# Reordered per-block schedule on the Vector and Tensor engines, and a wider pre-add before the first-layer sum

A Trainium2 kernel in raw Bass, reviewed for correctness before it was run.

## The reference

~~~python
import numpy as np
import jax
import jax.numpy as jnp
def _softmax(x, axis=-1):
    return jax.nn.softmax(x, axis=axis)
def _gelu(x):
    return jax.nn.gelu(x, approximate=True)
def _silu(x):
    return jax.nn.silu(x)
def _sigmoid(x):
    return jax.nn.sigmoid(x)
def _layernorm(x, axis=-1, eps=1e-05):
    m = jnp.mean(x, axis=axis, keepdims=True)
    v = jnp.var(x, axis=axis, keepdims=True)
    return (x - m) / jnp.sqrt(v + eps)
def _scatter_add(tgt, idx, src, axis=0):
    return tgt.at[idx].add(src)
def _segment_sum(src, seg, n):
    return jax.ops.segment_sum(src, seg, n)
kernel_name = 'mk_gnn_resnorm_d1_gnn_r32_1c1727'
def setup_inputs(seed: int=0):
    np.random.seed(seed)
    _w = jnp.asarray
    def _rec_inputs():
        import jax
        import jax.numpy as jnp
        _gk = jax.random.key(seed)
        x = -0.001812 + 1 * jax.random.normal(jax.random.fold_in(_gk, 1), (3125, 32), jnp.float32)
        _s = jax.random.randint(jax.random.fold_in(_gk, 2), (25000,), 0, 3125, jnp.int32)
        _d = jax.random.randint(jax.random.fold_in(_gk, 3), (25000,), 0, 3125, jnp.int32)
        _loop = jnp.arange(3125, dtype=jnp.int32)
        src = jnp.concatenate([_s, _d, _loop])
        dst = jnp.concatenate([_d, _s, _loop])
        _o = jnp.argsort(dst, stable=True)
        src = src[_o]
        dst = dst[_o]
        edge_attr_10 = jax.random.uniform(jax.random.fold_in(_gk, 12), (53125, 10), jnp.float32, 0.0, 0.999998)
        edge_attr_3 = 0.00158508 + 0.999651 * jax.random.normal(jax.random.fold_in(_gk, 13), (53125, 3), jnp.float32)
        edge_weight = jax.random.uniform(jax.random.fold_in(_gk, 14), (53125,), jnp.float32, 0.0, 0.999997)
        return (x, src, dst, edge_attr_10, edge_attr_3, edge_weight)
    x, src, dst, edge_attr_10, edge_attr_3, edge_weight = _rec_inputs()
    def _L0_gnn_setup():
        import jax, jax.numpy as jnp
        import numpy as np
        SQRT3 = 3.0 ** 0.5
        def _mlp(emb, w1, w2):
            h = jax.nn.relu(emb @ w1 / jnp.sqrt(jnp.float32(w1.shape[0])))
            return h @ w2 / jnp.sqrt(jnp.float32(w2.shape[0]))
        key = jax.random.key(seed)
        ks = jax.random.split(key, 10)
        N, E = (10000, 5000)
        x = jax.random.normal(ks[0], (N, 32), jnp.float32)
        edge_src = jax.random.randint(ks[1], (E,), 0, N)
        edge_dst = jax.random.randint(ks[2], (E,), 0, N)
        edge_vec = jax.random.normal(ks[3], (E, 3), jnp.float32)
        emb = jax.random.uniform(ks[4], (E, 10), jnp.float32)
        norm = jax.random.uniform(ks[5], (E,), jnp.float32)
        fc1_w1 = jax.random.normal(ks[6], (10, 16), jnp.float32)
        fc1_w2 = jax.random.normal(ks[7], (16, 512), jnp.float32)
        fc2_w1 = jax.random.normal(ks[8], (10, 16), jnp.float32)
        fc2_w2 = jax.random.normal(ks[9], (16, 384), jnp.float32)
        return dict(x=x, edge_src=edge_src, edge_dst=edge_dst, edge_vec=edge_vec, emb=emb, norm=norm, num_nodes=N, fc1_w1=fc1_w1, fc1_w2=fc1_w2, fc2_w1=fc2_w1, fc2_w2=fc2_w2)
    _L0_gnn_all = _L0_gnn_setup()
    _L0_gnn_in = {k: v for k, v in _L0_gnn_all.items() if k in ('fc1_w1', 'fc1_w2', 'fc2_w1', 'fc2_w2')}
    del _L0_gnn_all
    return {'x': x, 'src': src, 'dst': dst, 'edge_attr_10': edge_attr_10, 'edge_attr_3': edge_attr_3, 'edge_weight': edge_weight, 'L0_gnn_fc1_w1': _L0_gnn_in['fc1_w1'], 'L0_gnn_fc1_w2': _L0_gnn_in['fc1_w2'], 'L0_gnn_fc2_w1': _L0_gnn_in['fc2_w1'], 'L0_gnn_fc2_w2': _L0_gnn_in['fc2_w2']}
def reference(x, src, dst, edge_attr_10, edge_attr_3, edge_weight, L0_gnn_fc1_w1, L0_gnn_fc1_w2, L0_gnn_fc2_w1, L0_gnn_fc2_w2):
    import jax
    import jax.numpy as jnp
    def _L0_gnn_ref(x, edge_src, edge_dst, edge_vec, emb, norm, num_nodes, fc1_w1, fc1_w2, fc2_w1, fc2_w2):
        import jax, jax.numpy as jnp
        import numpy as np
        SQRT3 = 3.0 ** 0.5
        def _mlp(emb, w1, w2):
            h = jax.nn.relu(emb @ w1 / jnp.sqrt(jnp.float32(w1.shape[0])))
            return h @ w2 / jnp.sqrt(jnp.float32(w2.shape[0]))
        E = edge_vec.shape[0]
        r = edge_vec / jnp.linalg.norm(edge_vec, axis=1, keepdims=True)
        sh1 = SQRT3 * r
        xs, xd = (x[edge_src], x[edge_dst])
        s1 = jnp.concatenate([xs[:, :8], xd[:, :8]], axis=1)
        v1 = jnp.concatenate([xs[:, 8:].reshape(E, 8, 3), xd[:, 8:].reshape(E, 8, 3)], axis=1)
        w = _mlp(emb, fc1_w1, fc1_w2)
        Wss = w[:, 0:128].reshape(E, 16, 8)
        Wvv = w[:, 128:256].reshape(E, 16, 8)
        Wsv = w[:, 256:384].reshape(E, 16, 8)
        Wvs = w[:, 384:512].reshape(E, 16, 8)
        a1 = 1.0 / jnp.sqrt(32.0)
        vdot1 = jnp.einsum('euk,ek->eu', v1, sh1) / SQRT3
        s_t = a1 * (jnp.einsum('eu,euw->ew', s1, Wss) + jnp.einsum('eu,euw->ew', vdot1, Wvv))
        v_t = a1 * (jnp.einsum('eu,euw->ew', s1, Wsv)[:, :, None] * sh1[:, None, :] + jnp.einsum('euk,euw->ewk', v1, Wvs))
        w2 = _mlp(emb, fc2_w1, fc2_w2)
        Ass = w2[:, 0:64].reshape(E, 8, 8)
        Avv = w2[:, 64:128].reshape(E, 8, 8)
        Bss = w2[:, 128:192].reshape(E, 8, 8)
        Bvv = w2[:, 192:256].reshape(E, 8, 8)
        Csv = w2[:, 256:320].reshape(E, 8, 8)
        Cvs = w2[:, 320:384].reshape(E, 8, 8)
        a2 = 1.0 / jnp.sqrt(16.0)
        vdot2 = jnp.einsum('euk,ek->eu', v_t, sh1) / SQRT3
        scal = a2 * (jnp.einsum('eu,euw->ew', s_t, Ass) + jnp.einsum('eu,euw->ew', vdot2, Avv))
        gates = a2 * (jnp.einsum('eu,euw->ew', s_t, Bss) + jnp.einsum('eu,euw->ew', vdot2, Bvv))
        vecs = a2 * (jnp.einsum('eu,euw->ew', s_t, Csv)[:, :, None] * sh1[:, None, :] + jnp.einsum('euk,euw->ewk', v_t, Cvs))
        edge_out = jnp.concatenate([jnp.tanh(scal), (vecs * jnp.tanh(gates)[:, :, None]).reshape(E, 24)], axis=1)
        edge_out = edge_out * norm[:, None]
        return jax.ops.segment_sum(edge_out, edge_dst, num_segments=num_nodes)
    x = _layernorm(x + _L0_gnn_ref(x, src, dst, edge_attr_3, edge_attr_10, edge_weight, 3125, L0_gnn_fc1_w1, L0_gnn_fc1_w2, L0_gnn_fc2_w1, L0_gnn_fc2_w2), axis=-1)
    return x
_drawn_inputs = setup_inputs
def setup_inputs(seed=0):
    import zlib
    import numpy as np
    out = dict(_drawn_inputs(seed))
    spreads = {}
    factors = {}
    for name, (base, spread) in spreads.items():
        noise = np.random.default_rng([zlib.crc32(name.encode()), seed]).standard_normal(out[name].shape)
        drawn = base * np.exp(spread * noise) if base else spread * noise
        out[name] = jnp.asarray(drawn.astype(out[name].dtype))
    for name, factor in factors.items():
        out[name] = (out[name] * factor).astype(out[name].dtype)
    return out
~~~

## The kernel before

This version passed the check below.

Parts that the change does not touch are left out, as marked.

~~~python
import math
from contextlib import ExitStack
import concourse.bass as bass
from concourse import mybir
F32 = mybir.dt.float32
BF16 = mybir.dt.bfloat16
I32 = mybir.dt.int32
ALU = mybir.AluOpType
ACT = mybir.ActivationFunctionType
AX = mybir.AxisListType
N = 3125
E = 53125
D = 32
P = 125
T = 5
BE = P * T
NB = E // BE
J = 16
W = 8
V1 = 16
V2 = 8
K1 = 6
K2 = 8
C1 = 4 * V1 * W
C2 = 6 * V2 * W
WIN = 64
HALF1 = 2
KS1 = K1 - 1
KS2 = K2 - 2
SLOTS = ((0, 0), (0, 1), (0, 2), (1, 0), (1, 1), (2, 0))
S = len(SLOTS)
NT = N // P
RING = 4
GROUPS = (((0, 2, 0), (2, 2, 2), (4, 1, 0)), ((0, 2, 2), (2, 2, 0), (4, 1, 2)))
NG = len(GROUPS[0])
SQRT3 = math.sqrt(3.0)
EPS = 1e-5
class Block:
    def __init__(self, turn, c):
        self.turn, self.c = turn, c
    def __add__(self, d):
        return Block(self.turn, self.c + d)
    def times(self, k, plus=0):
        if isinstance(self.turn, int):
            return k * (RING * self.turn + self.c) + plus
        return self.turn * (RING * k) + (k * self.c + plus)
    def turns(self, k, plus=0):
        return self.turn * k + (k * (self.c // RING) + plus)
    def pairs(self, k, plus=0):
        return self.turn * (RING // 2 * k) + (k * (self.c // 2) + plus)
    @property
    def known(self):
        return self.c if isinstance(self.turn, int) else min(max(self.c, RING), NB - RING)
    @property
    def real(self):
        return 0 <= self.c < NB or not isinstance(self.turn, int)
def program(nc, x, src, dst, emb, vec, weight, w11, w12, w21, w22, out):
    ctx = ExitStack()
    with ctx:
        def sb(name, shape, dt=F32):
            return ctx.enter_context(nc.sbuf_tensor(name, shape, dt))
        def sem(name):
            return ctx.enter_context(nc.semaphore(name))
        ident = sb("ident", [128, 128])
        iota_i = sb("iota_i", [P, P], I32)
        iota = sb("iota", [P, P])
        ones = sb("ones", [P, 1])
        slot_mask = sb("slot_mask", [S * J, 4])
        w2f = sb("w2f", [S * J, C1 + C2])
        w2part = [sb(f"w2part{n}", [S * J, C1 + C2], BF16) for n in range(3)]
        w2s = sb("w2s", [S * J, C1 + C2], BF16)
        w1bd = sb("w1bd", [T * 10, T, 2, J])
        ident_h = sb("ident_h", [P, P], BF16)
        rank_i = sb("rank_i", [WIN, 1], I32)
        rank = sb("rank", [WIN, 1])
        no_rows = sb("no_rows", [WIN, D])
        dst_b = sb("dst_b", [NB, BE], I32)
        dstf_b = sb("dstf_b", [NB, BE])
        wgt_b = sb("wgt_b", [NB, BE])
        n2_b = sb("n2_b", [NB, BE])
        nrm_b = sb("nrm_b", [NB, BE])
        inv_b = sb("inv_b", [NB, BE])
        place_b = sb("place_b", [NB, BE])
        ext = sb("ext", [NB, 4])
        misfits = sb("misfits", [1, 1], I32)
        bases = sb("bases", [1, NB], I32)
        geo_dram = nc.dram_tensor("geo_dram", (E, 5), F32, kind="Internal").ap()
        place_dram = nc.dram_tensor("place_dram", (E,), F32, kind="Internal").ap()
        x_dram = nc.dram_tensor("x_dram", (N + WIN, D), F32, kind="Internal").ap()
        src_r = [sb(f"src{n}", [P, T], I32) for n in range(RING)]
        dst_r = [sb(f"dst{n}", [P, T], I32) for n in range(RING)]
        emb_r = [sb(f"emb{n}", [P, T * 10]) for n in range(RING)]
        geo_r = [sb(f"geo{n}", [P, T, 5]) for n in range(RING)]
        x_r = [sb(f"x{n}", [P, T, 2, D]) for n in range(RING)]
        h_r = [sb(f"h{n}", [P, T, 2, J]) for n in range(2)]
        hp_r = [sb(f"hp{n}", [P, 2, T, S, J], BF16) for n in range(2)]
        ht_r = [[sb(f"ht{k}_{n}", [S * J, T * P], BF16) for n in range(2)] for k in range(2)]
        f1_r = [sb(f"f1_{n}", [P, T, K1, V1]) for n in range(2)]
        f2_r = [sb(f"f2_{n}", [P, T, K2, V2]) for n in range(2)]
        embt_r = [sb(f"embt{n}", [T * 10, P]) for n in range(2)]
        p1_r = [sb(f"p1_{n}", [P, T, K1, V1, W]) for n in range(2)]
        p2_r = [sb(f"p2_{n}", [P, T, K2, V2, W]) for n in range(2)]
        vec_b = p2_r[1][0:NB].rearrange("p t k u w -> p (t k u w)")[:, 0:3 * BE].rearrange("p (e k) -> p e k", k=3)
        geo_b = p1_r[1][0:NB].rearrange("p t k u w -> p (t k u w)")[:, 0:5 * BE].rearrange("p (e k) -> p e k", k=5)
        th_r = [sb(f"th{n}", [P, T, 2, W]) for n in range(2)]
        eo_r = [sb(f"eo{n}", [P, T, W + D]) for n in range(2)]
        oh_r = [sb(f"oh{n}", [P, T, WIN]) for n in range(2)]
        far = sb("far", [P, T, WIN])
        place_r = [sb(f"place{n}", [WIN, BE]) for n in range(2)]
        window_r = [sb(f"window{n}", [WIN, D]) for n in range(2)]
        far_t = sb("far_t", [WIN, T, P])
        oht_r = [sb(f"oht{n}", [WIN, T, P]) for n in range(2)]
        tmp1 = sb("tmp1", [P, T, 3, V1])
        tmp5 = sb("tmp5", [P, T, V1])
        tmp2 = sb("tmp2", [P, T, 3, W])
        tmp3 = sb("tmp3", [P, T, 3, W])
        tmp4 = sb("tmp4", [P, T, 3, W])
        acc = sb("acc", [D, N + WIN])
        eo_all = sb("eo_all", [P, NB, T * D])
        eo_s = sb("eo_s", [P, T, D])
        dst_all = sb("dst_all", [P, NB, T], I32)
        dst_w = sb("dst_w", [P, T])
        oh_w = sb("oh_w", [P, T, P])
        xn = sb("xn", [P, NT, D])
        yn = sb("yn", [P, NT, D])
        st = sb("st", [P, 6, NT])
        ps = ctx.enter_context(nc.psum_tensor("ps", [128, 8, 512], F32))
        embt_ps = ps[0:T * 10, 6, 0:P]
        h_ps = ps[0:P, 6, 128:128 + T * 2 * J]
        rows_ps = ps[0:P, 6, 288:288 + T * D].rearrange("p (t d) -> p t d", t=T)
        ht_ps = ps[0:S * J, 7, :].bitcast(BF16)[:, 0:T * (P + 1)].rearrange("r (t e) -> r t e", t=T)[:, :, 0:P]
        node_ps = ps[0:D, 7, 384:384 + WIN]
        sum1 = ps[0:P, 4, 0:T * KS1 * W].rearrange("p (t g w) -> p t g w", t=T, g=KS1)
        sum2 = ps[0:P, 5, 0:T * KS2 * W].rearrange("p (t g w) -> p t g w", t=T, g=KS2)
        w1_loaded = sem("w1_loaded")
        w2_loaded = sem("w2_loaded")
        bases_loaded = sem("bases_loaded")
        nodes_loaded = sem("nodes_loaded")
        vec_loaded = sem("vec_loaded")
        dst_loaded = sem("dst_loaded")
        weight_loaded = sem("weight_loaded")
        pool_consts = sem("pool_consts")
        zeroed = sem("zeroed")
        iota_ready = sem("iota_ready")
        ident_ready = sem("ident_ready")
        geo_copied = sem("geo_copied")
        w2_scaled = sem("w2_scaled")
# ... lines 148 to 214 left out
        HEAD = 5
        TURNS = (NB - 2 - HEAD) // RING
# ... lines 217 to 318 left out
        def _(pool):
# ... lines 320 to 350 left out
            def f1_make(b):
# ... lines 352 to 358 left out
                nc.gpsimd.tensor_tensor(f1[:, :, 0, :], tmp5[:], tmp1[:, :, 2, :], ALU.add).then_inc(f1_made, 1)
            def h_rest(b, part):
                pool.wait_ge(part_ready[part], b.times(1, 1))
                slot = [n for n, (k, _) in enumerate(SLOTS) if k == part][0]
                h = h_r[b.c % 2][:]
                nc.gpsimd.tensor_tensor(h, h, hp_r[b.c % 2][:, :, :, slot, :].rearrange("p k t j -> p t k j"),
# ... lines 365 to 391 left out
        def _(act):
# ... lines 393 to 404 left out
            def f1_copies(b):
# ... lines 406 to 408 left out
                if b.known >= 2:
                    act.wait_ge(p1_done, b.times(2 * NG, -2 * NG))
                xs = x_r[n][:]
                for k, of in ((1, xs[:, :, :, 0:8]), (2, xs[:, :, :, 0:8])) + tuple(
# ... lines 413 to 426 left out
            def f2_copies(b):
                if b.known >= 2:
                    act.wait_ge(p2_done, b.times(2 * NG, -2 * NG))
                act.wait_ge(sum1_done, b.times(1, 1))
                nc.scalar.copy(f2_r[b.c % 2][:, :, 2:5, :],
# ... lines 432 to 437 left out
            def hidden(b):
# ... lines 439 to 441 left out
                nc.scalar.activation(h_r[b.c % 2][:].rearrange("p t n j -> p (t n j)"), h_ps, ACT.Relu,
                                     scale=1.0 / math.sqrt(10.0)).then_inc(h_ready, 1)
            def h_part(b, part):
                slots = [n for n, (k, _) in enumerate(SLOTS) if k == part]
                if part == 0:
                    act.wait_ge(h_ready, b.times(1, 1))
                    if b.known >= 2:
                        act.wait_ge(ht_done[1], b.times(1, -1))
                else:
                    act.wait_ge(rest_ready, b.times(2, part))
                hp, h = hp_r[b.c % 2], h_r[b.c % 2]
                for k in range(2):
                    last = nc.scalar.copy(hp[:, k, :, slots[0]:slots[-1] + 1, :],
                                          h[:, :, k, :].unsqueeze(2).to_broadcast([P, T, len(slots), J]))
                last.then_inc(part_ready[part], 1)
            def ht_copy(b, k):
                if b.known >= 2:
                    act.wait_ge((w1_done, w2_done)[k], b.times(NG, -NG))
                act.wait_ge(ht_done[k], b.times(1, 1))
                nc.scalar.copy(ht_r[k][b.c % 2][:].rearrange("r (t e) -> r t e", t=T), ht_ps).then_inc(ht_copied[k], 1)
# ... lines 462 to 522 left out
        def _(dve):
# ... lines 524 to 544 left out
            link(nc.vector.tensor_reduce(ext[:, 1:2], place_b[:], AX.X, ALU.min))
            link(nc.vector.tensor_scalar(ext[:, 0:1], ext[:, 0:1], 0.0, None, ALU.is_gt))
            link(nc.vector.tensor_scalar(ext[:, 1:2], ext[:, 1:2], 1.0 - WIN, None, ALU.is_lt))
            nc.vector.tensor_tensor(ext[:, 2:3], ext[:, 0:1], ext[:, 1:2], ALU.add).then_inc(misfit_parts, 1)
            dve.wait_ge(misfit_sum, 1)
            nc.vector.tensor_copy(misfits[:], ps[0:1, 5, 0:1]).then_inc(misfits_ready, 1)
            dve.wait_ge(norm_ready, 1)
            link(nc.vector.reciprocal(inv_b[:], nrm_b[:]))
            link(nc.vector.tensor_tensor(dstf_b[:], n2_b[:], inv_b[:], ALU.mult))
            link(nc.vector.tensor_tensor(dstf_b[:], dstf_b[:], inv_b[:], ALU.mult))
            link(nc.vector.tensor_scalar(dstf_b[:], dstf_b[:], -0.5, 1.5, ALU.mult, ALU.add))
            link(nc.vector.tensor_tensor(inv_b[:], inv_b[:], dstf_b[:], ALU.mult))
            dve.wait_ge(geo_copied, 2)
            nc.vector.tensor_tensor(geo_b[:, :, 0:3], vec_b, inv_b[:].unsqueeze(2).to_broadcast([NB, BE, 3]),
                                    ALU.mult).then_inc(geo_ready, 1)
            for n in range(2):
                dve.wait_ge(w2_part, n + 1)
                nc.vector.tensor_tensor(w2f[:], w2f[:], w2part[n][:], ALU.subtract).then_inc(w2_rest, 1)
            link(nc.vector.tensor_scalar(w2s[:], w2part[0][:], slot_mask[:, 0:1], None, ALU.mult))
            dve.wait_ge(w2_part, 3)
            for n in (1, 2):
                last = nc.vector.scalar_tensor_tensor(out=w2s[:], in0=w2part[n][:], scalar=slot_mask[:, n:n + 1],
                                                      in1=w2s[:], op0=ALU.mult, op1=ALU.add)
                if n == 1:
                    link(last)
            last.then_inc(w2_ready, 1)
            nc.vector.memset(acc[:], 0.0)
            def f2_make(b, part):
                f2, dirs = f2_r[b.c % 2], directions(b, W)
                if part == 0:
                    dve.wait_ge(f2_copied, b.times(1, 1))
                    nc.vector.tensor_tensor(tmp2[:], sum1[:, :, 1:2, :].to_broadcast([P, T, 3, W]), dirs,
                                            ALU.mult).then_inc(f2_step, 1)
                elif part == 1:
                    dve.wait_ge(f2_step, b.times(5, 1))
                    nc.vector.tensor_tensor(f2[:, :, 5:8, :], tmp2[:], sum1[:, :, 2:5, :], ALU.add).then_inc(f2_step, 1)
                elif part == 2:
                    dve.wait_ge(f2_step, b.times(5, 2))
                    nc.vector.tensor_tensor(tmp3[:], f2[:, :, 5:8, :], dirs, ALU.mult).then_inc(f2_step, 1)
                else:
                    dve.wait_ge(f2_step, b.times(5, 3))
                    for k in range(2):
                        nc.vector.tensor_reduce(f2[:, :, k, :], tmp3[:].rearrange("p t k u -> p t u k"), AX.X,
                                                ALU.add).then_inc(f2_step, 1)
            def times(wps, f, p):
                _, t, k, u, w = p.shape
                k_w = wps.shape[2]
                if k_w == k:
                    return nc.vector.tensor_tensor(p.rearrange("p t k u w -> p t (k u) w"),
                                                   wps.rearrange("p t k (u w) -> p t (k u) w", w=w),
                                                   f.rearrange("p t k u -> p t (k u)").unsqueeze(3).to_broadcast([P, t, k * u, w]),
                                                   ALU.mult)
                return nc.vector.tensor_tensor(p, wps.rearrange("p t k (u w) -> p t k u w", w=w).to_broadcast([P, t, k, u, w]),
                                               f.unsqueeze(4).to_broadcast([P, t, k, u, w]), ALU.mult)
            def products1(b, first, end):
                f1, p1 = f1_r[b.c % 2], p1_r[b.c % 2]
                dve.wait_ge(f1_made, b.times(1, 1))
                if b.known >= 2 and first == 0:
                    dve.wait_ge(sum1_done, b.times(1, -1))
                for n in range(first, end):
                    t, tiles, bank = GROUPS[0][n]
                    wps = ps[0:P, bank:bank + tiles, :].rearrange("p t (g v) -> p t g v", g=4)
                    dve.wait_ge(w1_done, b.times(NG, n + 1))
                    times(wps[:, :, 0:3], f1[:, t:t + tiles, 0:3], p1[:, t:t + tiles, 0:3]).then_inc(p1_done, 1)
                    times(wps[:, :, 3:4], f1[:, t:t + tiles, 3:6], p1[:, t:t + tiles, 3:6]).then_inc(p1_done, 1)
            def fold1(b):
                p1 = p1_r[b.c % 2]
                dve.wait_ge(p1_done, b.times(2 * NG, 2 * NG))
                vv, ss = (p1[:, :, k].rearrange("p t u w -> p t (u w)") for k in (0, 1))
                nc.vector.tensor_tensor(ss, ss, vv, ALU.add).then_inc(fold1_done, 1)
            def halve1(b):
                p1 = p1_r[b.c % 2]
                dve.wait_ge(fold1_done, b.times(1, 1))
                lo, hi = (p1[:, :, 1:K1, a:a + HALF1, :].rearrange("p t k u w -> p t k (u w)") for a in (0, V1 - HALF1))
                nc.vector.tensor_tensor(lo, lo, hi, ALU.add).then_inc(half1_done, 1)
            def products2(b, first, end):
                f2, p2 = f2_r[b.c % 2], p2_r[b.c % 2]
                if first == 0:
                    dve.wait_ge(f2_step, b.times(5, 5))
                    if b.known >= 2:
                        dve.wait_ge(sum2_done, b.times(1, -1))
                for n in range(first, end):
                    t, tiles, bank = GROUPS[1][n]
                    wps = ps[0:P, bank:bank + tiles, 0:C2].rearrange("p t (g v) -> p t g v", g=6)
                    dve.wait_ge(w2_done, b.times(NG, n + 1))
                    times(wps[:, :, 0:5], f2[:, t:t + tiles, 0:5], p2[:, t:t + tiles, 0:5]).then_inc(p2_done, 1)
                    times(wps[:, :, 5:6], f2[:, t:t + tiles, 5:8], p2[:, t:t + tiles, 5:8]).then_inc(p2_done, 1)
            def fold2(b):
                p2 = p2_r[b.c % 2]
                dve.wait_ge(p2_done, b.times(2 * NG, 2 * NG))
                vv, ss = (p2[:, :, k:k + 2].rearrange("p t k u w -> p t (k u w)") for k in (0, 2))
                nc.vector.tensor_tensor(ss, ss, vv, ALU.add).then_inc(fold2_done, 1)
            def output(b, part):
                eo, geo = eo_r[b.c % 2], geo_r[b.c % RING]
                if part == 0:
                    dve.wait_ge(tanh_done, b.times(1, 1))
                    nc.vector.tensor_tensor(tmp4[:], sum2[:, :, 2:3, :].to_broadcast([P, T, 3, W]), directions(b, W),
                                            ALU.mult).then_inc(out_step, 1)
                elif part == 1:
                    dve.wait_ge(out_step, b.times(3, 1))
                    nc.vector.tensor_tensor(tmp4[:], tmp4[:], sum2[:, :, 3:6, :], ALU.add).then_inc(out_step, 1)
                elif part == 2:
                    if b.known >= 2:
                        dve.wait_ge(node_done, b.times(1, -1))
                        dve.wait_ge(eo_kept[b.c % 2], b.pairs(16))
                    nc.vector.tensor_tensor(eo[:, :, 0:2 * W], th_r[b.c % 2][:].rearrange("p t k w -> p t (k w)"),
                                            geo[:, :, 4:5].to_broadcast([P, T, 2 * W]), ALU.mult).then_inc(out_step, 1)
                else:
                    dve.wait_ge(out_step, b.times(3, 3))
                    nc.vector.tensor_tensor(eo[:, :, 2 * W:].rearrange("p t (u k) -> p t k u", k=3), tmp4[:],
                                            eo[:, :, 0:W].unsqueeze(2).to_broadcast([P, T, 3, W]), ALU.mult).then_inc(eo_done, 1)
            def accumulate(b):
                base = dve.value_load(bases[0:1, bass.ds(b.times(1), 1)], min_val=0, max_val=N - 1)
                dve.wait_ge(node_done, b.times(1, 1))
                if b.known >= 1:
                    dve.wait_ge(acc_done, b.times(1))
                nodes = acc[:, bass.ds(base, WIN)]
                nc.vector.tensor_tensor(nodes, nodes, node_ps, ALU.add).then_inc(acc_done, 1)
            def step(b):
                if b.real:
                    products1(b, 0, 2)
                if (b + -3).real:
                    accumulate(b + -3)
                if b.real:
                    products1(b, 2, NG)
                if (b + -1).real:
                    f2_make(b + -1, 0)
                if b.real:
                    fold1(b)
                if (b + -1).real:
                    f2_make(b + -1, 1)
                if b.real:
                    halve1(b)
                if (b + -1).real:
                    f2_make(b + -1, 2)
                if (b + -1).real:
                    f2_make(b + -1, 3)
                if (b + -2).real:
                    output(b + -2, 0)
                if (b + -1).real:
                    products2(b + -1, 0, 1)
                if (b + -2).real:
                    output(b + -2, 1)
                if (b + -1).real:
                    products2(b + -1, 1, NG)
                if (b + -2).real:
                    output(b + -2, 2)
                if (b + -1).real:
                    fold2(b + -1)
                if (b + -2).real:
                    output(b + -2, 3)
            step(Block(0, -2))
            step(Block(0, -1))
            dve.wait_ge(bases_loaded, 16)
            steps(dve, step, 3)
            flag = dve.value_load(misfits[0:1, 0:1], min_val=0, max_val=2 * NB)
            with dve.If(flag):
                dve.wait_ge(fb_loaded, 16)
                dve.wait_ge(acc_done, NB)
                nc.vector.memset(acc[:], 0.0).then_inc(fb_step, 1)
                dve.wait_ge(fb_step, 1)
                with dve.Fori(0, NB) as i:
                    nc.vector.tensor_copy(dst_w[:], dst_all[:, bass.ds(i, 1), :].rearrange("p b t -> p (b t)")).then_inc(fb_step, 1)
                    nc.vector.tensor_copy(eo_s[:].rearrange("p t d -> p (t d)"),
                                          eo_all[:, bass.ds(i, 1), :].rearrange("p b n -> p (b n)")).then_inc(fb_step, 1)
                    dve.wait_ge(fb_step, i * (2 + 2 * NT) + 3)
                    dve.sem_inc(fb_turn, 1)
                    with dve.Fori(0, NT) as m:
                        nc.vector.tensor_tensor(oh_w[:], iota[:].unsqueeze(1).to_broadcast([P, T, P]),
                                                dst_w[:].unsqueeze(2).to_broadcast([P, T, P]), ALU.is_equal).then_inc(fb_oh, 1)
                        dve.wait_ge(fb_oh, i * NT + m + 1)
                        nc.vector.tensor_scalar(dst_w[:], dst_w[:], -float(P), None, ALU.add).then_inc(fb_step, 1)
                        dve.wait_ge(fb_mm, i * NT + m + 1)
                        nodes = acc[:, bass.ds(m * P, P)]
                        nc.vector.tensor_tensor(nodes, nodes, ps[0:D, 0, 0:P], ALU.add).then_inc(fb_step, 1)
                        dve.wait_ge(fb_step, i * (2 + 2 * NT) + m * 2 + 5)
                nc.vector.engine_nop().then_inc(sums_ready, 1)
            with dve.Else():
                dve.wait_ge(acc_done, NB)
                nc.vector.engine_nop().then_inc(sums_ready, 1)
            turned = [0]
            def chain(ins):
                turned[0] += 1
                ins.then_inc(ln_step, 1)
                dve.wait_ge(ln_step, turned[0])
            def wide(a):
                return a.unsqueeze(2).to_broadcast([P, NT, D])
            dve.wait_ge(nodes_loaded, 16)
            dve.wait_ge(nodes_turned, 1)
            chain(nc.vector.tensor_tensor(yn[:].rearrange("p m d -> p (m d)"), xn[:].rearrange("p m d -> p (m d)"),
                                          ps[0:P].rearrange("p b c -> p (b c)")[:, 0:NT * D], ALU.add))
            chain(nc.vector.tensor_reduce(st[:, 0, :], yn[:], AX.X, ALU.add))
            chain(nc.vector.tensor_scalar(st[:, 0, :], st[:, 0, :], 1.0 / D, None, ALU.mult))
            chain(nc.vector.tensor_tensor(yn[:], yn[:], wide(st[:, 0, :]), ALU.subtract))
            chain(nc.vector.tensor_tensor(xn[:], yn[:], yn[:], ALU.mult))
            chain(nc.vector.tensor_reduce(st[:, 5, :], xn[:], AX.X, ALU.add))
            nc.vector.tensor_scalar(st[:, 1, :], st[:, 5, :], 1.0 / D, EPS, ALU.mult, ALU.add).then_inc(var_ready, 1)
            dve.wait_ge(std_ready, 1)
            chain(nc.vector.reciprocal(st[:, 3, :], st[:, 2, :]))
            chain(nc.vector.tensor_tensor(st[:, 4, :], st[:, 3, :], st[:, 1, :], ALU.mult))
            chain(nc.vector.tensor_tensor(st[:, 4, :], st[:, 4, :], st[:, 3, :], ALU.mult))
            chain(nc.vector.tensor_scalar(st[:, 4, :], st[:, 4, :], -0.5, 1.5, ALU.mult, ALU.add))
            chain(nc.vector.tensor_tensor(st[:, 3, :], st[:, 3, :], st[:, 4, :], ALU.mult))
            nc.vector.tensor_tensor(yn[:], yn[:], wide(st[:, 3, :]), ALU.mult).then_inc(y_ready, 1)
        @block.tensor
        def _(pe):
            idn = ident[0:P, 0:P]
            pe.wait_ge(pool_consts, 5)
            def ht(b, k):
                pe.wait_ge(part_ready[2], b.times(1, 1))
                if k == 1:
                    pe.wait_ge(ht_copied[0], b.times(1, 1))
                elif b.known >= 1:
                    pe.wait_ge(ht_copied[1], b.times(1))
                if k == 0 and b.known >= 4:
                    pe.wait_ge(acc_done, b.times(1, -3))
                for t in range(T):
                    last = nc.tensor.transpose(ht_ps[:, t, :],
                                               hp_r[b.c % 2][:, k, t].rearrange("p s j -> p (s j)"), ident_h[:])
                last.then_inc(ht_done[k], 1)
            def w(b, k, n):
                if n == 0:
                    pe.wait_ge(ht_copied[k], b.times(1, 1))
                    if k == 0 and b.known == 0:
                        pe.wait_ge(w2_ready, 1)
                if k == 0 and n < 2 and b.known == 1:
                    pe.wait_ge(p1_done, 2 * NG)
                if n == 2:
                    pe.wait_ge((p1_done, p2_done)[k], b.times(2 * NG, 2))
                elif k == 0 and b.known >= 2:
                    pe.wait_ge(p2_done, b.times(2 * NG, 2 * (n + 2 - 2 * NG)))
                elif k == 1 and n == 0:
                    pe.wait_ge(p1_done, min_block(b + 1, 2 * NG, 4))
                elif k == 1:
                    pe.wait_ge(p1_done, min_block(b + 1, 2 * NG, 6))
                t, tiles, bank = GROUPS[k][n]
                cols = slice(0, C1) if k == 0 else slice(C1, C1 + C2)
                for i in range(tiles):
                    last = nc.tensor.matmul(ps[0:P, bank + i, 0:cols.stop - cols.start],
                                            ht_r[k][b.c % 2][:, P * (t + i):P * (t + i) + P], w2s[:, cols],
                                            start=True, stop=True)
                last.then_inc((w1_done, w2_done)[k], 1)
            def min_block(b, k, plus):
                return k * NB if isinstance(b.turn, int) and b.c >= NB else b.times(k, plus)
            def sums(u, left, p, dest):
                return nc.tensor.matmul(dest, idn, p[:, :, :, u, :], start=(u == 0), stop=(u == left - 1))
            def sum_1(b, u):
                left = V1 - HALF1
                if u == 0:
                    pe.wait_ge(half1_done, b.times(1, 1))
                    if b.known >= 1:
                        pe.wait_ge(f2_step, b.times(5, -3))
                last = sums(u, left, p1_r[b.c % 2][:, :, 1:K1], sum1)
                if u == left - 1:
                    last.then_inc(sum1_done, 1)
            def sum_2(b, u):
                if u == 0:
                    pe.wait_ge(fold2_done, b.times(1, 1))
                    if b.known == 0:
                        pe.wait_ge(misfits_ready, 1)
                    if b.known >= 1:
                        pe.wait_ge(out_step, b.times(3, -1))
                last = sums(u, V2, p2_r[b.c % 2][:, :, 2:K2], sum2)
                if u == V2 - 1:
                    last.then_inc(sum2_done, 1)
            def over_nodes(b):
                pe.wait_ge(oh_done, b.times(1, 1))
                pe.wait_ge(ht_copied[1], min_block(b + 3, 1, 1))
                pe.wait_ge(eo_done, b.times(1, 1))
                for t in range(T):
                    last = nc.tensor.matmul(node_ps, eo_r[b.c % 2][:, t, W:W + D], oh_r[b.c % 2][:, t, :],
                                            start=(t == 0), stop=(t == T - 1))
                last.then_inc(node_done, 1)
            def embt(b):
                n = b.c % RING
                pe.wait_ge(emb_loaded[n], b.turns(16, 16))
                if b.known >= 1:
                    pe.wait_ge(h_ready, b.times(1))
                nc.tensor.matmul(embt_ps, emb_r[n][:], idn, start=True, stop=True).then_inc(embt_done, 1)
            def rows(b):
                pe.wait_ge(window_loaded[b.c % 2], b.pairs(32, 32))
                pe.wait_ge(oht_done, b.times(1, 1))
                for t in range(T):
                    last = nc.tensor.matmul(rows_ps[:, t, :], oht_r[b.c % 2][:, t, :], window_r[b.c % 2][:],
                                            start=True, stop=True)
                last.then_inc(rows_done, 1)
            def first_layer(b):
                pe.wait_ge(embt_copied, b.times(1, 1))
                pe.wait_ge(rows_copied, b.times(1, 1))
                if b.known == 0:
                    pe.wait_ge(w1_loaded, 16 * 2 * T)
                nc.tensor.matmul(h_ps, embt_r[b.c % 2][:], w1bd[:].rearrange("r t n j -> r (t n j)"),
                                 start=True, stop=True).then_inc(h_done, 1)
            def step(b):
                def part(which, lo, hi):
                    if which == 1 and b.real:
                        for u in range(lo, hi):
                            sum_1(b, u)
                    if which == 2 and (b + -2).real:
                        for u in range(lo, hi):
                            sum_2(b + -2, u)
                if (b + 2).real:
                    embt(b + 2)
                    rows(b + 2)
                if (b + -3).real:
                    over_nodes(b + -3)
                part(2, 0, 2)
                if b.real:
                    w(b, 0, 2)
                part(2, 2, 4)
                if (b + 2).real:
                    first_layer(b + 2)
                if (b + -1).real:
                    w(b + -1, 1, 0)
                part(2, 4, 6)
                if (b + 1).real:
                    ht(b + 1, 0)
                part(2, 6, 8)
                if (b + -1).real:
                    w(b + -1, 1, 1)
                part(1, 0, 3)
                if (b + 1).real:
                    ht(b + 1, 1)
                part(1, 3, 6)
                if (b + -1).real:
                    w(b + -1, 1, 2)
                part(1, 6, 8)
                if (b + 1).real:
                    w(b + 1, 0, 0)
                part(1, 8, 11)
                if (b + 1).real:
                    w(b + 1, 0, 1)
                part(1, 11, V1 - HALF1)
            pe.wait_ge(misfit_parts, 1)
            nc.tensor.matmul(ps[0:1, 5, 0:1], ext[:, 2:3], ones[0:NB, :], start=True, stop=True).then_inc(misfit_sum, 1)
            step(Block(0, -2))
            pe.wait_ge(ident_ready, 1)
            step(Block(0, -1))
            steps(pe, step, 3)
            flag = pe.value_load(misfits[0:1, 0:1], min_val=0, max_val=2 * NB)
            with pe.If(flag):
                with pe.Fori(0, NB) as i:
                    with pe.Fori(0, NT) as m:
                        pe.wait_ge(fb_oh, i * NT + m + 1)
                        for t in range(T):
                            last = nc.tensor.matmul(ps[0:D, 0, 0:P], eo_s[:, t, :], oh_w[:, t, :],
                                                    start=(t == 0), stop=(t == T - 1))
                        last.then_inc(fb_mm, 1)
            with pe.Else():
                pe.nop()
            pe.wait_ge(sums_ready, 1)
            for m in range(NT):
                b, at = divmod(m * D, 512)
                last = nc.tensor.transpose(ps[0:P, b, at:at + D], acc[:, m:N:NT], ident[0:D, 0:D])
            last.then_inc(nodes_turned, 1)
def kernel(x, src, dst, edge_attr_10, edge_attr_3, edge_weight,
           L0_gnn_fc1_w1, L0_gnn_fc1_w2, L0_gnn_fc2_w1, L0_gnn_fc2_w2):
    import numpy as np
    import concourse.bacc as bacc
    from concourse.bass_utils import run_bass_kernel_spmd
    nc = bacc.Bacc("TRN2", target_bir_lowering=False, num_devices=1)
    given = {"x": x, "src": src, "dst": dst, "emb": edge_attr_10, "vec": edge_attr_3, "weight": edge_weight,
             "w11": L0_gnn_fc1_w1, "w12": L0_gnn_fc1_w2, "w21": L0_gnn_fc2_w1, "w22": L0_gnn_fc2_w2}
    arrays, args = {}, {}
    for name, a in given.items():
        a = np.ascontiguousarray(a)
        arrays[f"in_{name}"] = a
        args[name] = nc.dram_tensor(f"in_{name}", a.shape, mybir.dt.from_np(a.dtype), kind="ExternalInput").ap()
    args["out"] = nc.dram_tensor("out_y", (N, D), F32, kind="ExternalOutput").ap()
    program(nc, **args)
    r = run_bass_kernel_spmd(nc, [arrays], core_ids=[0])
    return r.results[0]["out_y"]
~~~

## The change

The change shifts work between the engines of a software-pipelined GNN edge kernel. The Vector engine now adds three of the sixteen input channels pairwise in `halve1`, so the Tensor engine's identity-matmul sum takes 13 steps instead of 14. All of a block's first-layer products now run together, with the first step of the previous block's `f2_make` straight behind them and the node accumulation after that. The Tensor engine correspondingly issues the last first-layer weight group before the node matmul of the older block, and runs the first four `sum_2` steps as one stretch.

~~~diff
--- before.py
+++ after.py
@@ -23,9 +23,9 @@
 K2 = 8
 C1 = 4 * V1 * W
 C2 = 6 * V2 * W
 WIN = 64
-HALF1 = 2
+HALF1 = 3
 KS1 = K1 - 1
 KS2 = K2 - 2
 SLOTS = ((0, 0), (0, 1), (0, 2), (1, 0), (1, 1), (2, 0))
 S = len(SLOTS)
@@ -661,15 +661,13 @@
                 nodes = acc[:, bass.ds(base, WIN)]
                 nc.vector.tensor_tensor(nodes, nodes, node_ps, ALU.add).then_inc(acc_done, 1)
             def step(b):
                 if b.real:
-                    products1(b, 0, 2)
+                    products1(b, 0, NG)
+                if (b + -1).real:
+                    f2_make(b + -1, 0)
                 if (b + -3).real:
                     accumulate(b + -3)
-                if b.real:
-                    products1(b, 2, NG)
-                if (b + -1).real:
-                    f2_make(b + -1, 0)
                 if b.real:
                     fold1(b)
                 if (b + -1).real:
                     f2_make(b + -1, 1)
@@ -845,14 +843,13 @@
                             sum_2(b + -2, u)
                 if (b + 2).real:
                     embt(b + 2)
                     rows(b + 2)
+                if b.real:
+                    w(b, 0, 2)
                 if (b + -3).real:
                     over_nodes(b + -3)
-                part(2, 0, 2)
-                if b.real:
-                    w(b, 0, 2)
-                part(2, 2, 4)
+                part(2, 0, 4)
                 if (b + 2).real:
                     first_layer(b + 2)
                 if (b + -1).real:
                     w(b + -1, 1, 0)
~~~

## The check

The check is the build for the chip, then a run in the instruction-level simulator with its race detector on. The run must end, and the outputs must be finite and agree with the reference within bounds. The ways it can end:

A. it passes
B. a data race: two accesses to the same memory (SBUF, PSUM or DRAM) that nothing orders, a PSUM bank conflict among them
C. a semaphore race: a wait that different increments can meet, or an increment or clear that is not ordered with a wait and can change what the wait sees
D. deadlock or hang: instructions wait on each other for ever, whether the build finds the cycle, the simulator stops, or the run times out
E. NaN or inf turns up in an output or on the way
F. wrong values: finite, but they differ from the reference by more than the check allows
G. a read of memory that was never written or still holds another tile's data, or an access out of bounds
H. the build refuses the kernel: no space, an operand or instruction that the hardware rules do not allow, or a check of the builder such as low-precision accumulation
I. the chip stops the program with an error

## The review, before the run

**HALF1 = 3.** `halve1` adds channels 13:16 into 0:3. The slices are disjoint, and `(u w)` merges to 24 contiguous elements. `sum_1` uses `left = V1 - HALF1 = 13`, and the parts 0-3, 3-6, 6-8, 8-11 and 11-13 cover u = 0..12 once. `stop` and `sum1_done` fall on u = 12, which the last part reaches. Channels 13..15 are already folded in. Only the rounding order changes.

`sum_1` waits `half1_done`, `halve1` waits `fold1_done`, and `fold1` waits for all six `p1_done` increments. Reuse of `p1_r` is still held by `sum1_done` at `b.times(1, -1)`. Safe.

**PSUM banks 0-3.** `w(b,0,2)` writes bank 0 earlier in Tensor order. It still waits `p1_done >= 6b+2`, so both reads of group 0 have ended. `products1(b,1)` meanwhile reads banks 2 and 3.
- `w(b-1,1,0)` waits 6b+4 before taking banks 2 and 3; `w(b-1,1,1)` waits 6b+6 before banks 0 and 1.
- `w(b+1,0,0)` and `w(b+1,0,1)` wait `p2_done` 6b-2 and 6b.
- The order of `w1_done` increments is unchanged. None of these waits relied on `over_nodes` or `sum_2` coming first.

**Bank 7 (`ht_ps` and `node_ps`).** This is the bank affected by moving `accumulate`.
- `over_nodes(b-3)` waits `ht_copied[1]` for block b, so ScalarE has left the bank.
- `ht(b+1,0)` waits `acc_done >= b-2`, which includes `accumulate(b-3)`. The guard `b.known >= 4` first applies when block 0 is accumulated.
- The next `over_nodes` comes behind that transpose.
- At the tail there is no `ht`. There `over_nodes(b)` waits `eo_done` for b, and `output(b,3)` follows `accumulate(b-1)` in the Vector queue.
- The five node matmuls remain contiguous, so no other `start` clears their bits.

**Banks 4 and 5.** `f2_make(b-1,0)` reads `sum1` after `f2_copied`. `sum_1(b,0)` waits `f2_step >= 5b-3`, both Vector reads of block b-1. `sum_2(b-2,0)` waits `out_step` and `fold2_done`, as before.

**Cycles.** `products1(b,2)` needs `w(b,0,2)`, whose own wait is only for `products1(b,0)`. That needs `f1_made(b)`, the first weight group from Tensor step b-1, and `sum1_done` for b-2. None needs the moved node matmul. `over_nodes(b-3)` then needs `eo_done(b-3)` from Vector step b-1.

A new edge is `f2_make(b-1,0)` before `accumulate(b-3)`. Now `ht(b+1,0)` waits, through `acc_done`, on ScalarE's `f2_copies(b-1)`. The visible waits of `f2_copies(b-1)` are `sum1_done(b-1)`, raised at the end of Tensor step b-1, and `p2_done` through block b-3. Both are earlier.

A hang would need ScalarE to place `ht_copy(b+1,0)` or the tanh of b-2 before `f2_copies(b-1)`. That step order is left out. In Tensor order `sum1_done(b-1)` precedes both of their inputs, so the natural ScalarE order is safe. This deserves the least trust.

A cycle through `oh_r` reuse would need Pool or ScalarE to build `oh(b-1)` before block b's f1 work. `oh(b-1)` would wait for `node_done(b-3)`, now behind `products1(b,0)`. Such an early one-hot is unlikely, since `over_nodes` consumes it two steps later.

**Start and end.** At step 0, `w(0,0,2)` precedes `w(1,0,0)`, whose wait `p1_done >= 6` is met by block 0. Step 3 first accumulates, after `f2_make(2,0)`. At the tail `min_block` caps waits at totals, and `real` drops the same calls as before.

**Vector-only buffers.** `tmp2` is rewritten only after the previous block's `f2_make` part 1. `acc` updates still chain through `acc_done`. Operand shapes remain valid and no new memory is read.

Chances: A 86%, B 4%, C 1%, D 6%, E 0.5%, F 1%, G 0.5%, H 0.5%, I 0.5%.

Forecast: A

## The result

The version passed the check.

## An earlier try

An earlier version of this change deadlocked:

~~~text
DeadlockException: Deadlock detected!
simulate(): machine quiescent with 23 timeline(s) still parked — deadlock:
  core 0 I-118: parked on SemWait { wait: SyncWait { sync_type: semaphore, id: 118, ant_name: Some("geo_ready"), wait_mode: sem_ge_imm, wait_value: Some(1), wait_reg: None }, receive_overhead_ns: 0 }
  core 0 I-1715: parked on SemWait { wait: SyncWait { sync_type: semaphore, id: 160, ant_name: Some("rest_ready"), wait_mode: sem_ge_imm, wait_value: Some(1), wait_reg: None }, receive_overhead_ns: 8 }
  core 0 I-1716: parked on DeviceAcquire { device: Engine { engine: Activation, component: WAIT_STAGE }, role: OTHER, parts: DeviceParts { mask: 65535, mode: 0 } }
  core 0 I-1718: parked on DeviceAcquire { device: Engine { engine: Activation, component: WAIT_STAGE }, role: OTHER, parts: DeviceParts { mask: 65535, mode: 0 } }
  core 0 I-1719: parked on DeviceAcquire { device: Engine { engine: Activation, component: WAIT_STAGE }, role: OTHER, parts: DeviceParts { mask: 65535, mode: 0 } }
  core 0 I-1720: parked on DeviceAcquire { device: Engine { engine: Activation, component: WAIT_STAGE }, role: OTHER, parts: DeviceParts { mask: 65535, mode: 0 } }
[cut]
~~~

From that version to this one:

~~~diff
--- before.py
+++ after.py
@@ -18,19 +18,19 @@
 J = 16
 W = 8
 V1 = 16
 V2 = 8
 K1 = 6
 K2 = 8
 C1 = 4 * V1 * W
 C2 = 6 * V2 * W
 WIN = 64
-HALF1 = 4
+HALF1 = 3
 KS1 = K1 - 1
 KS2 = K2 - 2
 SLOTS = ((0, 0), (0, 1), (0, 2), (1, 0), (1, 1), (2, 0))
 S = len(SLOTS)
 NT = N // P
 RING = 4
 GROUPS = (((0, 2, 0), (2, 2, 2), (4, 1, 0)), ((0, 2, 2), (2, 2, 0), (4, 1, 2)))
 NG = len(GROUPS[0])
 SQRT3 = math.sqrt(3.0)
@@ -866,18 +866,20 @@
                 if (b + -1).real:
                     w(b + -1, 1, 2)
                 part(1, 6, 8)
                 if (b + 1).real:
                     w(b + 1, 0, 0)
                 part(1, 8, 11)
                 if (b + 1).real:
                     w(b + 1, 0, 1)
                 part(1, 11, V1 - HALF1)
+            pe.wait_ge(misfit_parts, 1)
+            nc.tensor.matmul(ps[0:1, 5, 0:1], ext[:, 2:3], ones[0:NB, :], start=True, stop=True).then_inc(misfit_sum, 1)
             step(Block(0, -2))
             pe.wait_ge(ident_ready, 1)
             step(Block(0, -1))
             steps(pe, step, 3)
             flag = pe.value_load(misfits[0:1, 0:1], min_val=0, max_val=2 * NB)
             with pe.If(flag):
                 with pe.Fori(0, NB) as i:
                     with pe.Fori(0, NT) as m:
                         pe.wait_ge(fb_oh, i * NT + m + 1)
~~~

## Which parts matter

Each of these was run through the same check:

- the change without its part at lines 27 to 27 (from `HALF1 = 2`) of the kernel before: passed the check
- the change without its part at lines 665 to 671 (from `products1(b, 0, 2)`) of the kernel before: passed the check
- the change without its part at lines 849 to 854 (from `if (b + -3).real:`) of the kernel before: passed the check

## Why

The version passed. It reorders work inside two in-order queues, so each moved piece must still find its producer ahead of whatever waits on it.

**First-layer products against the last weight group.** `products1(b, 0, NG)` now runs all three groups in one stretch, and its third group waits `w1_done` >= 3b+3. Tensor raises that in `w(b, 0, 2)`, which waits `p1_done` >= 6b+2. The first group's two increments meet that wait. A slip would be to put `w(b, 0, 2)` behind `ht(b+1, 0)`. That transpose waits for `accumulate(b-3)`, which now stands behind `products1(b, 0, NG)` in the Vector queue, and the two queues would wait on each other. Not run.

**Bank 7.** `ht_ps` and `node_ps` use disjoint columns but share the bank and partitions 0 to 31.
- `ht(b+1, 0)` waits `pe.wait_ge(acc_done, b.times(1, -3))`. For block b+1 that is b-2, the count after `accumulate(b-3)`.
- `over_nodes(b-3)` waits `pe.wait_ge(ht_copied[1], min_block(b + 3, 1, 1))`, which is b+1 copies, through block b.
- When the transposes have stopped, `eo_done` takes over. `output(b, 3)` stands behind `accumulate(b-1)` in the Vector queue.

Dropping the `acc_done` wait could let a transpose write the bank while Vector reads `node_ps`. Not run.

**The new edge through `f2_make(b-1, 0)`.** It now stands before `accumulate(b-3)`, so `ht(b+1, 0)` also depends on `f2_copied` of block b-1. `f2_copies(b-1)` waits `sum1_done` >= b, raised at the end of Tensor step b-1. It also waits `p2_done` >= 6(b-2), which is block b-3. Both producers come earlier than the transpose. The rest of `f2_copies` and ScalarE's own step order are left out above. The pass shows that it closes no cycle.

**The wider pre-add.** With `HALF1 = 3`, `halve1` folds channels 13:16 into 0:3. `sum_1` runs u = 0..12, and its last range `part(1, 11, V1 - HALF1)` reaches u = 12, where `sum1_done` is raised. The fixed ranges bound this constant. At 6, `left` is 10, yet `part(1, 8, 11)` would still issue u = 10 after the signal, a channel already folded in. Not run.

**The earlier try.** It differed in two places: `HALF1 = 4`, and no `misfit_sum` matmul at the head of the Tensor program. In Vector order, `dve.wait_ge(misfit_sum, 1)` comes before the multiply that raises `geo_ready`. In that try's Tensor program, nothing printed raises `misfit_sum` before `step(Block(0, -2))` or later. Vector would stop there, and everything behind `geo_ready` with it. The log agrees: I-118 is parked on `geo_ready` >= 1, and ScalarE on `rest_ready` >= 1.

The log is cut and does not print the wait on `misfit_sum`. `HALF1 = 4` with the matmul present was not run, but its counts close: twelve steps, ending at u = 11. The restored matmul is therefore the difference that explains the hang.

**Runs with a part left out.** Each passed: the old `HALF1`, the old Vector order, and the old Tensor order. So neither reordering depends on the other, and neither depends on the constant.

The evidence gives no times. It does not show whether the schedule is faster, nor which left-out ScalarE and Pool lines lie close to a cycle.

## On a chip

Nothing shown ran on a chip. The Trainium skill's PSUM page says that two engines on one bank and quadrant at once raise an error there, that colliding reads mostly return wrong data, and that a colliding Scalar or Vector write is mostly dropped; `ht_ps` and `node_ps` share such a quadrant and rest on the `acc_done`, `ht_copied` and `eo_done` waits in the code. The speed of the new order is also open.

## The review in hindsight

The forecast was right. The deciding step was the trace of the new edge: "Now `ht(b+1,0)` waits, through `acc_done`, on ScalarE's `f2_copies(b-1)`." The review wrote out the two visible waits of `f2_copies` and found both producers earlier in order. It also gave bank 7 its own treatment for the steady state, the first accumulated block and the tail, where a different wait takes over.

Its main remaining doubt, the order inside ScalarE's step, rested on lines left out above, and it said so. The run closed that doubt and the smaller one about the reuse of `oh_r`.

The review did not look at the start-up chain of `misfit_parts`, `misfit_sum` and `misfits_ready`. The change leaves those lines alone, so nothing was missed here. The earlier try, which lacked the `misfit_sum` matmul, points to this chain as the place where a hang did occur.

## What to carry to other kernels

When work moves inside an in-order queue, write each affected wait as a number for a general block and find the increment that meets it. Then check that this producer does not depend on the waiter, through queue order or through waits in other queues, at the first trips and at the tail as well. After a rewrite, also check that every start-up wait still has an instruction that raises its semaphore: an earlier version without the `misfit_sum` matmul deadlocked. Regions in disjoint columns of one PSUM bank and quadrant still need an order between engines.
